# A change to a kernel

A Trainium2 kernel in raw Bass. Each change is traced through the code before it is run; then its result is given, and at the end why.

## The inputs

From the reference program:

~~~python
kernel_name = 'mk_xattn_seq_d1_seqx_r4_a8b0ba'
_drawn_inputs = setup_inputs
def setup_inputs(seed: int=0):
    np.random.seed(seed)
    _w = jnp.asarray
    def _rec_inputs():
        import jax
        import jax.numpy as jnp
        _rk = jax.random.key(seed)
        x = -0.0003929 + 0.9999 * jax.random.normal(jax.random.fold_in(_rk, 1), (1, 2048, 256), jnp.float32)
        _lenS = 2048 - jax.random.randint(jax.random.fold_in(_rk, 7), (1,), 0, max(1, 2048 // 4) + 1, jnp.int32)
        _lenS2 = 1601 - jax.random.randint(jax.random.fold_in(_rk, 8), (1,), 0, max(1, 1601 // 4) + 1, jnp.int32)
        _ctx_1024P = jax.random.normal(jax.random.fold_in(_rk, 11), (1, 16, 256), jnp.float32)
        _ctx_1024c = jax.random.dirichlet(jax.random.fold_in(_rk, 511), 0.3 * jnp.ones((16,), jnp.float32), (1, 1601))
        _ctx_1024t = jnp.einsum('bsk,bkd->bsd', _ctx_1024c, _ctx_1024P)
        _ctx_1024t = _ctx_1024t * jax.lax.rsqrt(jnp.mean(jnp.square(_ctx_1024t)) + 1e-12) * 0.953939
        ctx_1024 = 0.000227908 + 0.99994 * (_ctx_1024t + 0.3 * jax.random.normal(jax.random.fold_in(_rk, 611), (1, 1601, 256), jnp.float32))
        itok_BxS_0_255 = jax.random.randint(jax.random.fold_in(_rk, 12), (1, 2048), 0, 64, jnp.int32)
        return (x, ctx_1024, itok_BxS_0_255)
    x, ctx_1024, itok_BxS_0_255 = _rec_inputs()
    def _L0_xattn_setup():
        import jax, jax.numpy as jnp
        import numpy as np
        import math
        EPS_RMS = 1.1920929e-07
        EPS_DEN = 1e-06
        def rmsnorm(x, gamma):
            ms = jnp.mean(x * x, axis=-1, keepdims=True)
            return x * jax.lax.rsqrt(ms + EPS_RMS) * gamma
        key = jax.random.key(seed)
        ks = jax.random.split(key, 8)
        B, T, K, D = (4, 1024, 64, 256)
        x_tokens = jax.random.normal(ks[0], (B, T, D), dtype=jnp.float32)
        ctx = jax.random.normal(ks[1], (B, K, D), dtype=jnp.float32)
        idx = jnp.sort(jax.random.randint(ks[2], (B, T), 0, K), axis=-1)
        s = 1.0 / math.sqrt(D)
        Wq = jax.random.normal(ks[3], (D, D), dtype=jnp.float32) * s
        Wk = jax.random.normal(ks[4], (D, D), dtype=jnp.float32) * s
        Wv = jax.random.normal(ks[5], (D, D), dtype=jnp.float32) * s
        Wo = jax.random.normal(ks[6], (D, D), dtype=jnp.float32) * s
        return {'x_tokens': x_tokens, 'ctx': ctx, 'ctx_index_per_token': idx, 'gamma_q': jnp.ones((D,), jnp.float32), 'gamma_kv': jnp.ones((D,), jnp.float32), 'Wq': Wq, 'Wk': Wk, 'Wv': Wv, 'Wo': Wo}
    _L0_xattn_all = _L0_xattn_setup()
    _L0_xattn_in = {k: v for k, v in _L0_xattn_all.items() if k in ('gamma_q', 'gamma_kv', 'Wq', 'Wk', 'Wv', 'Wo')}
    del _L0_xattn_all
    return {'x': x, 'ctx_1024': ctx_1024, 'itok_BxS_0_255': itok_BxS_0_255, 'L0_xattn_gamma_q': _L0_xattn_in['gamma_q'], 'L0_xattn_gamma_kv': _L0_xattn_in['gamma_kv'], 'L0_xattn_Wq': _L0_xattn_in['Wq'], 'L0_xattn_Wk': _L0_xattn_in['Wk'], 'L0_xattn_Wv': _L0_xattn_in['Wv'], 'L0_xattn_Wo': _L0_xattn_in['Wo']}
def setup_inputs(seed=0):
    import zlib
    import numpy as np
    out = dict(_drawn_inputs(seed))
    spreads = {'L0_xattn_gamma_q': (1.0, 0.2), 'L0_xattn_gamma_kv': (1.0, 0.2)}
    factors = {}
    for name, (base, spread) in spreads.items():
        noise = np.random.default_rng([zlib.crc32(name.encode()), seed]).standard_normal(out[name].shape)
        drawn = base * np.exp(spread * noise) if base else spread * noise
        out[name] = jnp.asarray(drawn.astype(out[name].dtype))
    for name, factor in factors.items():
        out[name] = (out[name] * factor).astype(out[name].dtype)
    return out
~~~

## The kernel

This version passes the check below. Parts that the changes do not touch are left out, as marked.

~~~python
from contextlib import ExitStack
import numpy as np
import concourse.bass as bass
from concourse import mybir
F32 = mybir.dt.float32
F32R = mybir.dt.float32r
I32 = mybir.dt.int32
ALU = mybir.AluOpType
ACT = mybir.ActivationFunctionType
AX_X = mybir.AxisListType.X
P = 128
EPS_RMS = 1.1920929e-07
EPS_DEN = 1e-06
HEADS = 16
NEIGHBOURS = 3
KEYS = 1601
HALF = P // 2
BLOCKS = -(-(KEYS + 1) // HALF)
ALIAS = BLOCKS * HALF - 1
ROWS = BLOCKS * HALF + 2
def local_attention(nc, x, x_t, ctx, ctx_t, index_row, index_cols, gamma_q, gamma_kv, wq_t, wkv_t, wo_t, y):
    T, D = x.shape
    HD = D // HEADS
    C = D // P
    PAIR = 2 * P
    PAIRS = T // PAIR
    LAST = PAIRS - 1
    ND = NEIGHBOURS * D
    G = 2 * ND
    NH = 2 * NEIGHBOURS * HEADS
    BOUND = EPS_DEN * HD
    SQUARE_SCALE = (BOUND / D) ** 0.5
    with ExitStack() as stack:
        def sb(name, shape, dt=F32):
            return stack.enter_context(nc.sbuf_tensor(name, shape, dt))
        def sem(name):
            return stack.enter_context(nc.semaphore(name))
# ... lines 38 to 41 left out
        gkv = sb("gkv", [P, C])
# ... lines 43 to 52 left out
        cx = sb("cx", [P, NEIGHBOURS, D])
        cx_sq = sb("cx_sq", [P, D])
# ... lines 55 to 66 left out
        xt = sb("xt", [P, 2, C, PAIR])
        x_sq = sb("x_sq", [P, D])
        bound = sb("bound", [P, T // P])
        onehot = sb("onehot", [P, T], F32R)
        q = sb("q", [P, 2, 2, D])
        prod = sb("prod", [P, G])
        score = sb("score", [P, NH])
        weight = sb("weight", [P, NH])
        total = sb("total", [P, 2 * HEADS])
        total_b = sb("total_b", [P, 2 * HEADS])
        inverse = sb("inverse", [P, 2 * HEADS])
        weight_n = sb("weight_n", [P, NH])
        wv = sb("wv", [P, 2, G])
        part = sb("part", [P, 2, D])
        o = sb("o", [P, 2, 2, D])
        o_t = sb("o_t", [P, 2, C, PAIR])
        y_sb = sb("y_sb", [P, 2, 2, D])
        far_key = sb("far_key", [P, 1])
# ... lines 85 to 88 left out
        far_k = sb("far_k", [P, PAIRS, G])
        far_v = sb("far_v", [P, PAIRS, G])
        ps_k = stack.enter_context(nc.psum_tensor("ps_k", [P, G], F32))
        ps_v = stack.enter_context(nc.psum_tensor("ps_v", [P, G], F32))
        ps_qy = stack.enter_context(nc.psum_tensor("ps_qy", [P, 2, D], F32))
        ps_t = stack.enter_context(nc.psum_tensor("ps_t", [P, C, PAIR], F32))
        in_index_part = sem("in_index_part")
        in_cx = sem("in_cx")
        in_cx_t = sem("in_cx_t")
        in_index = sem("in_index")
        in_index_rest = sem("in_index_rest")
# ... lines 100 to 130 left out
        q_copied = sem("q_copied")
        bound_ready = sem("bound_ready")
        k_picked = sem("k_picked")
        v_picked = sem("v_picked")
        multiplied = sem("multiplied")
        scored = sem("scored")
        weighed = sem("weighed")
        totalled = sem("totalled")
        bounded = sem("bounded")
        inverted = sem("inverted")
        normalised = sem("normalised")
        v_weighed = sem("v_weighed")
        half_summed = sem("half_summed")
        summed = sem("summed")
# ... lines 145 to 147 left out
        y_copied = sem("y_copied")
# ... lines 149 to 162 left out
        far_rows_squared = sem("far_rows_squared")
# ... lines 164 to 176 left out
        far_k_joined = sem("far_k_joined")
        far_v_joined = sem("far_v_joined")
        near_steps = dict(tg=cx_tg_ready, squared=rows_squared, mean=mean_ready, root=root_ready,
                          root_inv=root_inv_ready, ratio=ratio_ready, root_2=root_2_ready, rescale=rescale_ready,
                          projected=projected, scaled=scaled_ready, rounded=rounded, table=table_ready)
        far_steps = dict(tg=far_cx_tg_ready, squared=far_rows_squared, mean=far_mean_ready, root=far_root_ready,
                         root_inv=far_root_inv_ready, ratio=far_ratio_ready, root_2=far_root_2_ready,
                         rescale=far_rescale_ready, projected=far_projected, scaled=far_scaled, rounded=far_rounded,
                         table=far_table_ready)
# ... lines 186 to 192 left out
        TABLE_STEPS = 2 * NEIGHBOURS
        FAR_LOADS = 3 * 16
        def reach(eng, semaphore, value):
            if not isinstance(value, int) or value > 0:
                eng.wait_ge(semaphore, value)
        BANK = 512
        last_t = ps_k[:, 0:D].rearrange("p (c t) -> p c t", c=C)
        last_y = [ps_k[:, BANK:BANK + D], ps_k[:, 2 * BANK:2 * BANK + D]]
        @block.sync
        def _(sp):
            sp.dma_start(index_part[:], index_cols).then_inc(in_index_part, 16)
            sp.dma_start(cx[0:HALF], ctx3[0:HALF]).then_inc(in_cx, 16)
            sp.dma_start(cx[HALF:P], ctx3[0:HALF]).then_inc(in_cx, 16)
            sp.dma_start(wkv[:, :, 0:D], wkv_t_tiles[:, :, 0:D]).then_inc(in_k, 16)
            sp.dma_start(wq[:], wq_t.rearrange("(c p) n -> p c n", p=P)).then_inc(in_q, 16)
            def load(p):
                if p >= 2:
                    sp.wait_ge(in_x[p % 2], 32 * (p // 2))
                    sp.wait_ge(q_ready, p - 1)
                sp.dma_start(xt[:, p % 2], x_t_tiles[:, :, p * PAIR:(p + 1) * PAIR]).then_inc(in_x[p % 2], 16)
                sp.dma_start(xs[:, 2 * p:2 * p + 2], x_tiles[:, 2 * p:2 * p + 2]).then_inc(in_x[p % 2], 16)
            def store(p):
                sp.wait_ge(finished, p + 1)
                sp.dma_start(y_tiles[:, 2 * p:2 * p + 2], xs[:, 2 * p:2 * p + 2]).then_inc(stored, 16)
            load(0)
            sp.dma_start(wkv[:, :, D:2 * D], wkv_t_tiles[:, :, D:2 * D]).then_inc(in_v, 16)
            load(1)
            sp.dma_start(index_all[:, PAIR:T], index_row[:, PAIR:T].broadcast_to([P, T - PAIR])).then_inc(in_index_rest, 16)
            sp.dma_start(wo[:], wo_t.rearrange("(c p) n -> p c n", p=P)).then_inc(in_o, 16)
            sp.wait_ge(beyond_ready, 1)
            is_beyond = sp.value_load(beyond[0:1, 0:1], min_val=0, max_val=1)
            with sp.If(is_beyond > 0):
                sp.wait_ge(in_cx, 32)
                sp.wait_ge(in_cx_t, 32)
                with sp.Fori(1, BLOCKS) as b:
                    sp.wait_ge(far_table_ready, (b - 1) * TABLE_STEPS + 1)
                    sp.dma_start(cx_t[:], ctx_t_tiles[:, :, bass.ds(b * HALF, HALF + 2)]).then_inc(far_in, 16)
                    sp.dma_start(cx[0:HALF], ctx3[bass.ds(b * HALF, HALF)]).then_inc(far_in, 16)
                    sp.dma_start(cx[HALF:P], ctx3[bass.ds(b * HALF, HALF)]).then_inc(far_in, 16)
                sp.wait_ge(far_table_ready, (BLOCKS - 1) * TABLE_STEPS + 1)
                sp.dma_start(cx_t[:], ctx_t_tiles[:, :, 0:HALF + 2]).then_inc(far_in, 16)
                sp.dma_start(cx[0:HALF], ctx3[0:HALF]).then_inc(far_in, 16)
                sp.dma_start(cx[HALF:P], ctx3[0:HALF]).then_inc(far_in, 16)
            for p in range(PAIRS):
                if p + 2 <= LAST:
                    load(p + 2)
                if p >= 1:
                    store(p - 1)
            for a in range(2):
                sp.wait_ge(last_finished, a + 1)
                n = 2 * LAST + a
                sp.dma_start(y_tiles[:, n], xs[:, n]).then_inc(stored, 16)
            sp.wait_ge(stored, 16 * (PAIRS + 1))
        @block.scalar
        def _(act):
            act.dma_start(cx_t[:], ctx_t_tiles[:, :, 0:HALF + 2]).then_inc(in_cx_t, 16)
            act.dma_start(gkv[:], gamma_kv).then_inc(in_cx_t, 16)
            act.dma_start(gq[:], gamma_q).then_inc(in_q, 16)
            act.dma_start(index_all[:, 0:PAIR], index_row[:, 0:PAIR].broadcast_to([P, PAIR])).then_inc(in_index, 16)
            def row_roots(arrived, count, steps, n):
                act.wait_ge(arrived, count)
                for j in range(NEIGHBOURS):
                    reach(act, steps["squared"], n * NEIGHBOURS + j)
                    nc.scalar.activation(cx_sq[:], cx[:, j], ACT.Square,
                                         accum_out=sums[:, j:j + 1]).then_inc(steps["squared"], 1)
                act.wait_ge(steps["mean"], n + 1)
                nc.scalar.activation(root[:], mean[:], ACT.Sqrt).then_inc(steps["root"], 1)
            def round_table(kv, steps, n):
                for j in range(NEIGHBOURS):
                    act.wait_ge(steps["scaled"], n * TABLE_STEPS + kv * NEIGHBOURS + j + 1)
                    nc.scalar.activation(table[:, kv, j * D:(j + 1) * D], scaled[:, kv, j * D:(j + 1) * D],
                                         ACT.Copy).then_inc(steps["rounded"], 1)
            act.wait_ge(beyond_ready, 1)
            is_beyond = act.value_load(beyond[0:1, 0:1], min_val=0, max_val=1)
            with act.If(is_beyond > 0):
                act.wait_ge(in_cx, 32)
                nc.scalar.activation(cx_sq[:, 0:1], cx[:, 0, 0:1], ACT.Square).then_inc(far_rows_squared, 1)
                with act.Fori(1, BLOCKS) as b:
                    row_roots(far_in, b * FAR_LOADS, far_steps, b - 1)
                    round_table(0, far_steps, b - 1)
                    round_table(1, far_steps, b - 1)
                act.wait_ge(far_in, BLOCKS * FAR_LOADS)
                act.wait_ge(far_rows_squared, 1 + (BLOCKS - 1) * NEIGHBOURS)
            row_roots(in_cx, 32, near_steps, 0)
            def squares(p):
                act.wait_ge(in_x[p % 2], 32 * (p // 2 + 1))
                for n in (2 * p, 2 * p + 1):
                    reach(act, bound_ready, n)
                    nc.scalar.activation(x_sq[:], xs[:, n], ACT.Square, scale=SQUARE_SCALE,
                                         accum_out=bound[:, n:n + 1]).then_inc(bound_ready, 1)
            def copy_q(p):
                act.wait_ge(q_ready, p + 1)
                reach(act, multiplied, p - 1)
                nc.scalar.activation(q[:, p % 2], ps_qy[:], ACT.Copy).then_inc(q_copied, 1)
            def copy_turned(p):
                act.wait_ge(turned, p + 1)
                reach(act, y_ready, p - 1)
                nc.scalar.activation(o_t[:, p % 2], ps_t[:], ACT.Copy).then_inc(turned_copied, 1)
            def copy_y(p):
                act.wait_ge(y_ready, p + 1)
                reach(act, finished, p - 1)
                nc.scalar.activation(y_sb[:, p % 2], ps_qy[:], ACT.Copy).then_inc(y_copied, 1)
            round_table(0, near_steps, 0)
            copy_q(0)
            squares(0)
            round_table(1, near_steps, 0)
            copy_q(1)
            squares(1)
            for p in range(PAIRS + 1):
                if p >= 2:
                    copy_y(p - 2)
                if 1 <= p <= LAST:
                    copy_turned(p - 1)
                if p + 2 <= LAST:
                    copy_q(p + 2)
                    squares(p + 2)
            act.wait_ge(last_turned, 1)
            nc.scalar.activation(o_t[:, LAST % 2, :, 0:P], ps_t[:, :, 0:P], ACT.Copy).then_inc(last_turned_copied[0], 1)
        @block.vector
        def _(dve):
            def scale_context(arrived, count, steps):
                dve.wait_ge(arrived, count)
                for c in range(C):
                    first = cx_t[:, c, 0:HALF]
                    around = bass.AP(tensor=first.tensor, offset=first.offset,
                                     ap=[first.ap[0], [1, NEIGHBOURS], [0, 2], [1, HALF]])
                    nc.vector.tensor_scalar(cx_tg[:, c], around, gkv[:, c:c + 1], None,
                                            ALU.mult).then_inc(steps["tg"], 1)
            def invert_norm(steps, n):
                dve.wait_ge(steps["squared"], (n + 1) * NEIGHBOURS + (steps is far_steps))
                nc.vector.tensor_scalar(mean[:], sums[:], 1.0 / D, EPS_RMS, ALU.mult, ALU.add).then_inc(steps["mean"], 1)
                dve.wait_ge(steps["root"], n + 1)
                nc.vector.reciprocal(root_inv[:], root[:]).then_inc(steps["root_inv"], 1)
                dve.wait_ge(steps["root_inv"], n + 1)
                nc.vector.tensor_tensor(ratio[:], mean[:], root_inv[:], ALU.mult).then_inc(steps["ratio"], 1)
                dve.wait_ge(steps["ratio"], n + 1)
                nc.vector.tensor_tensor(root_2[:], root[:], ratio[:], ALU.add).then_inc(steps["root_2"], 1)
                dve.wait_ge(steps["root_2"], n + 1)
                nc.vector.reciprocal(rescale[:], root_2[:]).then_inc(steps["rescale"], 1)
                dve.wait_ge(steps["rescale"], n + 1)
            def fill_table(kv, steps, n):
                ps = (ps_k, ps_v)[kv]
                first = n * TABLE_STEPS + kv * NEIGHBOURS
                for j in range(NEIGHBOURS):
                    dve.wait_ge(steps["projected"], n * 4 + kv * 2 + j // 2 + 1)
                    nc.vector.tensor_scalar(scaled[:, kv, j * D:(j + 1) * D], ps[:, j * D:(j + 1) * D],
                                            rescale[:, j:j + 1], 2.0, ALU.mult, ALU.mult).then_inc(steps["scaled"], 1)
                for j in range(NEIGHBOURS):
                    at = slice(j * D, (j + 1) * D)
                    dve.wait_ge(steps["rounded"], first + j + 1)
                    nc.vector.tensor_tensor(table[HALF:P, kv, at], scaled[HALF:P, kv, at],
                                            table[HALF:P, kv, at].bitcast(F32), ALU.subtract).then_inc(steps["table"], 1)
# ... lines 345 to 359 left out
            def find(first, end):
                nc.vector.tensor_scalar(onehot[:, first:end], index_all[:, first:end], key[:, 0:1], None,
                                        ALU.is_equal).then_inc(onehot_ready, 1)
            dve.wait_ge(beyond_ready, 1)
            is_beyond = dve.value_load(beyond[0:1, 0:1], min_val=0, max_val=1)
            with dve.If(is_beyond > 0):
# ... lines 366 to 374 left out
                with dve.Fori(1, BLOCKS) as b:
                    scale_context(far_in, b * FAR_LOADS, far_steps)
                    nc.vector.tensor_scalar(far_key[:], far_key[:], float(HALF), None, ALU.add).then_inc(far_key_ready, 1)
                    dve.wait_ge(far_key_ready, b + 1)
                    invert_norm(far_steps, b - 1)
                    fill_table(0, far_steps, b - 1)
                    fill_table(1, far_steps, b - 1)
                    with dve.Fori(0, PAIRS) as p:
                        pair_index = index_all[:, bass.ds(p * PAIR, PAIR)]
                        nc.vector.tensor_scalar(far_alias[:], pair_index, -1.0, ALIAS + 1.0, ALU.is_equal,
                                                ALU.mult).then_inc(far_alias_ready, 1)
                        dve.wait_ge(far_alias_ready, (b - 1) * PAIRS + p + 1)
                        nc.vector.scalar_tensor_tensor(out=far_index[:], in0=pair_index, scalar=KEYS + 1.0,
                                                       in1=far_alias[:], op0=ALU.min, op1=ALU.add).then_inc(far_index_ready, 1)
                        dve.wait_ge(far_index_ready, (b - 1) * PAIRS + p + 1)
                        nc.vector.tensor_scalar(far_onehot[:], far_index[:], far_key[:, 0:1], None,
                                                ALU.is_equal).then_inc(far_onehot_ready, 1)
                        dve.wait_ge(far_picked, (b - 1) * PAIRS + p + 1)
                        for far, ps in ((far_k, ps_k), (far_v, ps_v)):
                            at = far[:, bass.ds(p, 1)].rearrange("p a g -> p (a g)")
                            nc.vector.tensor_tensor(at, at, ps[:], ALU.add).then_inc(far_added, 1)
                dve.wait_ge(far_added, 1 + 2 * PAIRS * (BLOCKS - 1))
                dve.wait_ge(far_in, BLOCKS * FAR_LOADS)
            scale_context(in_cx_t, 32, near_steps)
            dve.wait_ge(in_q, 32)
            for c in range(C):
                nc.vector.tensor_scalar(wq[:, c], wq[:, c], gq[:, c:c + 1], None, ALU.mult).then_inc(wq_ready, 1)
            dve.wait_ge(in_index, 16)
            find(0, PAIR)
            invert_norm(near_steps, 0)
            fill_table(0, near_steps, 0)
            by_pair = "p (a j d) -> p a j d"
            def add_far(ps, far, p, before, count, done):
                with dve.If(is_beyond > 0):
                    dve.wait_ge(before, count)
                    nc.vector.tensor_tensor(ps[:], ps[:], far[:, p], ALU.add).then_inc(done, 1)
                    dve.wait_ge(done, p + 1)
            def score_keys(p):
                dve.wait_ge(k_picked, p + 1)
                dve.wait_ge(q_copied, p + 1)
                reach(dve, scored, p)
                add_far(ps_k, far_k, p, k_picked, p + 1, far_k_joined)
                nc.vector.tensor_tensor(prod[:].rearrange(by_pair, a=2, j=NEIGHBOURS),
                                        ps_k[:].rearrange(by_pair, a=2, j=NEIGHBOURS),
                                        q[:, p % 2].unsqueeze(2).to_broadcast([P, 2, NEIGHBOURS, D]),
                                        ALU.mult).then_inc(multiplied, 1)
                dve.wait_ge(multiplied, p + 1)
                reach(dve, weighed, p)
                nc.vector.tensor_reduce(score[:], prod[:].rearrange("p (n d) -> p n d", d=HD), AX_X,
                                        ALU.add).then_inc(scored, 1)
                dve.wait_ge(scored, p + 1)
                nc.vector.scalar_tensor_tensor(out=weight[:], in0=score[:], scalar=0.0, in1=score[:], op0=ALU.max,
                                               op1=ALU.mult).then_inc(weighed, 1)
                dve.wait_ge(weighed, p + 1)
                nc.vector.tensor_reduce(total[:].rearrange("p (a h) -> p a h", a=2),
                                        weight[:].rearrange("p (a j h) -> p a h j", a=2, j=NEIGHBOURS), AX_X,
                                        ALU.add).then_inc(totalled, 1)
                dve.wait_ge(totalled, p + 1)
                dve.wait_ge(bound_ready, 2 * p + 2)
                nc.vector.scalar_tensor_tensor(out=total_b[:].rearrange("p (a h) -> p a h", a=2),
                                               in0=bound[:, 2 * p:2 * p + 2].unsqueeze(2).to_broadcast([P, 2, HEADS]),
                                               scalar=BOUND * EPS_RMS,
                                               in1=total[:].rearrange("p (a h) -> p a h", a=2), op0=ALU.add,
                                               op1=ALU.max).then_inc(bounded, 1)
                dve.wait_ge(bounded, p + 1)
                nc.vector.reciprocal(inverse[:], total_b[:]).then_inc(inverted, 1)
                dve.wait_ge(inverted, p + 1)
                nc.vector.tensor_tensor(weight_n[:].rearrange("p (a j h) -> p a j h", a=2, j=NEIGHBOURS),
                                        weight[:].rearrange("p (a j h) -> p a j h", a=2, j=NEIGHBOURS),
                                        inverse[:].rearrange("p (a h) -> p a h", a=2).unsqueeze(2).to_broadcast([P, 2, NEIGHBOURS, HEADS]),
                                        ALU.mult).then_inc(normalised, 1)
            def weigh_values(p):
                dve.wait_ge(normalised, p + 1)
                dve.wait_ge(v_picked, p + 1)
                reach(dve, summed, p - 1)
                add_far(ps_v, far_v, p, v_picked, p + 1, far_v_joined)
                nc.vector.tensor_tensor(wv[:, p % 2].rearrange("p (n d) -> p n d", d=HD),
                                        ps_v[:].rearrange("p (n d) -> p n d", d=HD),
                                        weight_n[:].unsqueeze(2).to_broadcast([P, NH, HD]),
                                        ALU.mult).then_inc(v_weighed, 1)
            score_keys(0)
            fill_table(1, near_steps, 0)
            dve.wait_ge(in_index_rest, 16)
            find(PAIR, T)
            weigh_values(0)
            for p in range(1, PAIRS):
                score_keys(p)
                weigh_values(p)
            w = wv[:, LAST % 2].rearrange(by_pair, a=2, j=NEIGHBOURS)
            dve.wait_ge(v_weighed, PAIRS)
            dve.wait_ge(summed, LAST)
            dve.wait_ge(turned, LAST - 1)
            for a in range(2):
                nc.vector.tensor_tensor(part[:, a], w[:, a, 0], w[:, a, 1], ALU.add).then_inc(last_half_summed, 1)
                dve.wait_ge(last_half_summed, a + 1)
                nc.vector.tensor_tensor(o[:, LAST % 2, a], part[:, a], w[:, a, 2], ALU.add).then_inc(last_summed, 1)
            dve.wait_ge(last_turned, 2)
            nc.vector.tensor_copy(o_t[:, LAST % 2, :, P:PAIR], last_t[:]).then_inc(last_turned_copied[1], 1)
            for a in range(2):
                dve.wait_ge(last_y_ready, a + 1)
                n = 2 * LAST + a
                nc.vector.tensor_tensor(xs[:, n], xs[:, n], last_y[a], ALU.add).then_inc(last_finished, 1)
        @block.gpsimd
        def _(pool):
            nc.gpsimd.memset(ident[:], 0.0).then_inc(ident_zero, 1)
            nc.gpsimd.iota(key_int[:], [[0, 1]], base=0, channel_multiplier=1).then_inc(key_int_ready, 1)
            pool.wait_ge(ident_zero, 1)
            nc.gpsimd.affine_select(out=ident[:], in_=ident[:], compare_op=ALU.not_equal, fill=1.0, base=0,
                                    pattern=[[-1, P]], channel_multiplier=1).then_inc(ident_ready, 1)
            def sum_neighbours(p):
                pool.wait_ge(v_weighed, p + 1)
                reach(pool, summed, p)
                w = wv[:, p % 2].rearrange(by_pair_pool, a=2, j=NEIGHBOURS)
                nc.gpsimd.tensor_tensor(part[:], w[:, :, 0], w[:, :, 1], ALU.add).then_inc(half_summed, 1)
                pool.wait_ge(half_summed, p + 1)
                reach(pool, turned, p - 1)
                nc.gpsimd.tensor_tensor(o[:, p % 2], part[:], w[:, :, 2], ALU.add).then_inc(summed, 1)
            def add_x(p):
                pool.wait_ge(y_copied, p + 1)
                nc.gpsimd.tensor_tensor(xs[:, 2 * p:2 * p + 2], xs[:, 2 * p:2 * p + 2], y_sb[:, p % 2],
                                        ALU.add).then_inc(finished, 1)
            by_pair_pool = "p (a j d) -> p a j d"
            for p in range(PAIRS + 1):
                if 1 <= p <= LAST:
                    sum_neighbours(p - 1)
                if p >= 2:
                    add_x(p - 2)
        @block.tensor
        def _(pe):
            def project_context(kv, steps, n):
                ps = (ps_k, ps_v)[kv]
                pe.wait_ge(steps["tg"], (n + 1) * C)
                for j in range(NEIGHBOURS):
                    for c in range(C):
                        rows = cx_tg[:, c, j].rearrange("p a v -> p (a v)")
                        last = nc.tensor.matmul(ps[:, j * D:(j + 1) * D], rows, wkv[:, c, kv * D:(kv + 1) * D],
                                                start=c == 0, stop=c == C - 1)
                    if j > 0:
                        last.then_inc(steps["projected"], 1)
            def pick(ps, onehots, kv):
                for a in range(2):
                    at = a * ND
                    while at < (a + 1) * ND:
                        end = min((a + 1) * ND, (at // BANK + 1) * BANK)
                        last = nc.tensor.matmul(ps[:, at:end], onehots[:, a * P:(a + 1) * P],
                                                table[:, kv, at - a * ND:end - a * ND], start=True, stop=True)
                        at = end
                return last
            def project_q(p):
                pe.wait_ge(in_x[p % 2], 32 * (p // 2 + 1))
                if p == 0:
                    pe.wait_ge(wq_ready, C)
                reach(pe, q_copied, p)
                reach(pe, y_copied, p - 3)
                for a in range(2):
                    for c in range(C):
                        last = nc.tensor.matmul(ps_qy[:, a], xt[:, p % 2, c, a * P:(a + 1) * P], wq[:, c],
                                                start=c == 0, stop=c == C - 1)
                last.then_inc(q_ready, 1)
            def pick_keys(p):
                pe.wait_ge(onehot_ready, 1 if p == 0 else 2)
                reach(pe, multiplied, p)
                pick(ps_k, onehot[:, p * PAIR:(p + 1) * PAIR], 0).then_inc(k_picked, 1)
            def pick_values(p):
                reach(pe, v_weighed, p)
                pick(ps_v, onehot[:, p * PAIR:(p + 1) * PAIR], 1).then_inc(v_picked, 1)
            def turn(p):
                pe.wait_ge(summed, p + 1)
                reach(pe, turned_copied, p)
                for a in range(2):
                    for c in range(C):
                        last = nc.tensor.transpose(ps_t[:, c, a * P:(a + 1) * P], o[:, p % 2, a, c * P:(c + 1) * P], ident[:])
                last.then_inc(turned, 1)
            def project_out(p):
                pe.wait_ge(turned_copied, p + 1)
                pe.wait_ge(q_copied, min(p + 4, PAIRS))
                reach(pe, y_copied, p)
                if p == 0:
                    pe.wait_ge(in_o, 16)
                for a in range(2):
                    for c in range(C):
                        last = nc.tensor.matmul(ps_qy[:, a], o_t[:, p % 2, c, a * P:(a + 1) * P], wo[:, c],
                                                start=c == 0, stop=c == C - 1)
                last.then_inc(y_ready, 1)
# ... lines 559 to 564 left out
            with pe.If(is_beyond > 0):
                pe.wait_ge(in_v, 16)
                with pe.Fori(1, BLOCKS) as b:
                    pe.wait_ge(far_added, (b - 1) * (2 * PAIRS) + 1)
                    project_context(0, far_steps, b - 1)
                    project_context(1, far_steps, b - 1)
                    with pe.Fori(0, PAIRS) as p:
                        pe.wait_ge(far_table_ready, b * TABLE_STEPS + 1)
                        pe.wait_ge(far_onehot_ready, (b - 1) * PAIRS + p + 1)
                        pe.wait_ge(far_added, ((b - 1) * PAIRS + p) * 2 + 1)
                        pick(ps_k, far_onehot, 0)
                        pick(ps_v, far_onehot, 1).then_inc(far_picked, 1)
                pe.wait_ge(far_added, 1 + 2 * PAIRS * (BLOCKS - 1))
            project_context(0, near_steps, 0)
            project_q(0)
            pe.wait_ge(table_ready, NEIGHBOURS)
            pick_keys(0)
            pe.wait_ge(in_v, 16)
            project_context(1, near_steps, 0)
            project_q(1)
            pe.wait_ge(table_ready, TABLE_STEPS)
            pick_values(0)
            for p in range(PAIRS):
                if p >= 2:
                    project_out(p - 2)
                if p + 1 <= LAST:
                    pick_keys(p + 1)
                if 1 <= p <= LAST:
                    turn(p - 1)
                if p + 2 <= LAST:
                    project_q(p + 2)
                if p + 1 <= LAST:
                    pick_values(p + 1)
            project_out(LAST - 1)
            pe.wait_ge(turned_copied, LAST)
            pe.wait_ge(multiplied, PAIRS)
            for a in range(2):
                pe.wait_ge(last_summed, a + 1)
                for c in range(C):
                    to = ps_t[:, c, 0:P] if a == 0 else last_t[:, c]
                    last = nc.tensor.transpose(to, o[:, LAST % 2, a, c * P:(c + 1) * P], ident[:])
                last.then_inc(last_turned, 1)
# ... lines 607 to 612 left out
def kernel(x, ctx_1024, itok_BxS_0_255, L0_xattn_gamma_q, L0_xattn_gamma_kv, L0_xattn_Wq, L0_xattn_Wk, L0_xattn_Wv,
# ... lines 614 to 636 left out
    args = {n: nc.dram_tensor(n, a.shape, mybir.dt.from_np(a.dtype), kind="ExternalInput").ap()
            for n, a in arrays.items()}
    y = nc.dram_tensor("y", x[0].shape, F32, kind="ExternalOutput").ap()
# ... lines 640 to 643 left out
~~~

## The check

Each version is built for the chip and then run in the instruction-level simulator with its race detector on. The run must end, and the outputs must be finite and agree with the reference within bounds. A version can fail by a data race, a semaphore race, a deadlock, NaN or inf, wrong values, a read of memory that it has not written, or a refusal by the build. The simulator fills memory that was never written with NaN and refuses most reads of bytes that still belong to an earlier tile.

## Change 1, to the kernel above

~~~diff
--- before.py
+++ after.py
@@ -70,12 +70,13 @@
         onehot = sb("onehot", [P, T], F32R)
         q = sb("q", [P, 2, 2, D])
         prod = sb("prod", [P, G])
-        score = sb("score", [P, NH])
+        score = sb("score", [P, 2, NH])
+        positive = sb("positive", [P, NH])
         weight = sb("weight", [P, NH])
         total = sb("total", [P, 2 * HEADS])
         total_b = sb("total_b", [P, 2 * HEADS])
         inverse = sb("inverse", [P, 2 * HEADS])
-        weight_n = sb("weight_n", [P, NH])
+        weight_n = sb("weight_n", [P, 2, NH])
         wv = sb("wv", [P, 2, G])
         part = sb("part", [P, 2, D])
         o = sb("o", [P, 2, 2, D])
@@ -134,6 +135,7 @@
         v_picked = sem("v_picked")
         multiplied = sem("multiplied")
         scored = sem("scored")
+        clipped = sem("clipped")
         weighed = sem("weighed")
         totalled = sem("totalled")
         bounded = sem("bounded")
@@ -196,8 +198,10 @@
             if not isinstance(value, int) or value > 0:
                 eng.wait_ge(semaphore, value)
         BANK = 512
-        last_t = ps_k[:, 0:D].rearrange("p (c t) -> p c t", c=C)
-        last_y = [ps_k[:, BANK:BANK + D], ps_k[:, 2 * BANK:2 * BANK + D]]
+        last_t = ps_v[:, 0:D].rearrange("p (c t) -> p c t", c=C)
+        last_y = [ps_v[:, BANK:BANK + D], ps_v[:, 2 * BANK:2 * BANK + D]]
+        def values_bank(p):
+            return ps_k if p == LAST else ps_v
         @block.sync
         def _(sp):
             sp.dma_start(index_part[:], index_cols).then_inc(in_index_part, 16)
@@ -233,11 +237,10 @@
                 sp.dma_start(cx_t[:], ctx_t_tiles[:, :, 0:HALF + 2]).then_inc(far_in, 16)
                 sp.dma_start(cx[0:HALF], ctx3[0:HALF]).then_inc(far_in, 16)
                 sp.dma_start(cx[HALF:P], ctx3[0:HALF]).then_inc(far_in, 16)
-            for p in range(PAIRS):
-                if p + 2 <= LAST:
-                    load(p + 2)
-                if p >= 1:
-                    store(p - 1)
+            for p in range(2, PAIRS):
+                load(p)
+            for p in range(LAST):
+                store(p)
             for a in range(2):
                 sp.wait_ge(last_finished, a + 1)
                 n = 2 * LAST + a
@@ -252,7 +255,7 @@
             def row_roots(arrived, count, steps, n):
                 act.wait_ge(arrived, count)
                 for j in range(NEIGHBOURS):
-                    reach(act, steps["squared"], n * NEIGHBOURS + j)
+                    reach(act, steps["squared"], n * NEIGHBOURS + j + (steps is far_steps))
                     nc.scalar.activation(cx_sq[:], cx[:, j], ACT.Square,
                                          accum_out=sums[:, j:j + 1]).then_inc(steps["squared"], 1)
                 act.wait_ge(steps["mean"], n + 1)
@@ -265,8 +268,8 @@
             act.wait_ge(beyond_ready, 1)
             is_beyond = act.value_load(beyond[0:1, 0:1], min_val=0, max_val=1)
             with act.If(is_beyond > 0):
-                act.wait_ge(in_cx, 32)
-                nc.scalar.activation(cx_sq[:, 0:1], cx[:, 0, 0:1], ACT.Square).then_inc(far_rows_squared, 1)
+                act.wait_ge(in_cx_t, 32)
+                nc.scalar.activation(cx_sq[:, 0:1], gkv[:, 0:1], ACT.Square).then_inc(far_rows_squared, 1)
                 with act.Fori(1, BLOCKS) as b:
                     row_roots(far_in, b * FAR_LOADS, far_steps, b - 1)
                     round_table(0, far_steps, b - 1)
@@ -292,17 +295,26 @@
                 act.wait_ge(y_ready, p + 1)
                 reach(act, finished, p - 1)
                 nc.scalar.activation(y_sb[:, p % 2], ps_qy[:], ACT.Copy).then_inc(y_copied, 1)
+            def weigh(p):
+                act.wait_ge(scored, 2 * p + 2)
+                reach(act, weighed, p)
+                nc.scalar.activation(positive[:], score[:, p % 2], ACT.Relu).then_inc(clipped, 1)
+                act.wait_ge(clipped, p + 1)
+                reach(act, normalised, p)
+                nc.scalar.activation(weight[:], positive[:], ACT.Square).then_inc(weighed, 1)
             round_table(0, near_steps, 0)
             copy_q(0)
             squares(0)
             round_table(1, near_steps, 0)
             copy_q(1)
             squares(1)
-            for p in range(PAIRS + 1):
-                if p >= 2:
-                    copy_y(p - 2)
-                if 1 <= p <= LAST:
-                    copy_turned(p - 1)
+            for p in range(PAIRS + 3):
+                if 1 <= p <= PAIRS:
+                    weigh(p - 1)
+                if p >= 4:
+                    copy_y(p - 4)
+                if 3 <= p <= LAST + 2:
+                    copy_turned(p - 3)
                 if p + 2 <= LAST:
                     copy_q(p + 2)
                     squares(p + 2)
@@ -404,31 +416,37 @@
             invert_norm(near_steps, 0)
             fill_table(0, near_steps, 0)
             by_pair = "p (a j d) -> p a j d"
-            def add_far(ps, far, p, before, count, done):
+            def join_far(p):
                 with dve.If(is_beyond > 0):
-                    dve.wait_ge(before, count)
-                    nc.vector.tensor_tensor(ps[:], ps[:], far[:, p], ALU.add).then_inc(done, 1)
-                    dve.wait_ge(done, p + 1)
-            def score_keys(p):
+                    if p <= LAST:
+                        dve.wait_ge(k_picked, p + 1)
+                        nc.vector.tensor_tensor(ps_k[:], ps_k[:], far_k[:, p], ALU.add).then_inc(far_k_joined, 1)
+                        dve.wait_ge(far_k_joined, p + 1)
+                    if p >= 2:
+                        dve.wait_ge(v_picked, p - 1)
+                        ps = values_bank(p - 2)
+                        nc.vector.tensor_tensor(ps[:], ps[:], far_v[:, p - 2], ALU.add).then_inc(far_v_joined, 1)
+                        dve.wait_ge(far_v_joined, p - 1)
+            def multiply_keys(p):
                 dve.wait_ge(k_picked, p + 1)
                 dve.wait_ge(q_copied, p + 1)
-                reach(dve, scored, p)
-                add_far(ps_k, far_k, p, k_picked, p + 1, far_k_joined)
+                reach(dve, scored, 2 * p)
                 nc.vector.tensor_tensor(prod[:].rearrange(by_pair, a=2, j=NEIGHBOURS),
                                         ps_k[:].rearrange(by_pair, a=2, j=NEIGHBOURS),
                                         q[:, p % 2].unsqueeze(2).to_broadcast([P, 2, NEIGHBOURS, D]),
                                         ALU.mult).then_inc(multiplied, 1)
+            def sum_heads(p, a):
                 dve.wait_ge(multiplied, p + 1)
-                reach(dve, weighed, p)
-                nc.vector.tensor_reduce(score[:], prod[:].rearrange("p (n d) -> p n d", d=HD), AX_X,
+                reach(dve, clipped, p - 1)
+                nc.vector.tensor_reduce(score[:, p % 2, a * NH // 2:(a + 1) * NH // 2],
+                                        prod[:, a * ND:(a + 1) * ND].rearrange("p (n d) -> p n d", d=HD), AX_X,
                                         ALU.add).then_inc(scored, 1)
-                dve.wait_ge(scored, p + 1)
-                nc.vector.scalar_tensor_tensor(out=weight[:], in0=score[:], scalar=0.0, in1=score[:], op0=ALU.max,
-                                               op1=ALU.mult).then_inc(weighed, 1)
+            def sum_weights(p):
                 dve.wait_ge(weighed, p + 1)
                 nc.vector.tensor_reduce(total[:].rearrange("p (a h) -> p a h", a=2),
                                         weight[:].rearrange("p (a j h) -> p a h j", a=2, j=NEIGHBOURS), AX_X,
                                         ALU.add).then_inc(totalled, 1)
+            def bound_total(p):
                 dve.wait_ge(totalled, p + 1)
                 dve.wait_ge(bound_ready, 2 * p + 2)
                 nc.vector.scalar_tensor_tensor(out=total_b[:].rearrange("p (a h) -> p a h", a=2),
@@ -436,35 +454,60 @@
                                                scalar=BOUND * EPS_RMS,
                                                in1=total[:].rearrange("p (a h) -> p a h", a=2), op0=ALU.add,
                                                op1=ALU.max).then_inc(bounded, 1)
+            def invert_total(p):
                 dve.wait_ge(bounded, p + 1)
                 nc.vector.reciprocal(inverse[:], total_b[:]).then_inc(inverted, 1)
+            def normalise(p):
                 dve.wait_ge(inverted, p + 1)
-                nc.vector.tensor_tensor(weight_n[:].rearrange("p (a j h) -> p a j h", a=2, j=NEIGHBOURS),
+                reach(dve, v_weighed, 2 * p - 2)
+                nc.vector.tensor_tensor(weight_n[:, p % 2].rearrange("p (a j h) -> p a j h", a=2, j=NEIGHBOURS),
                                         weight[:].rearrange("p (a j h) -> p a j h", a=2, j=NEIGHBOURS),
                                         inverse[:].rearrange("p (a h) -> p a h", a=2).unsqueeze(2).to_broadcast([P, 2, NEIGHBOURS, HEADS]),
                                         ALU.mult).then_inc(normalised, 1)
-            def weigh_values(p):
+            def weigh_values(p, a):
                 dve.wait_ge(normalised, p + 1)
                 dve.wait_ge(v_picked, p + 1)
                 reach(dve, summed, p - 1)
-                add_far(ps_v, far_v, p, v_picked, p + 1, far_v_joined)
-                nc.vector.tensor_tensor(wv[:, p % 2].rearrange("p (n d) -> p n d", d=HD),
-                                        ps_v[:].rearrange("p (n d) -> p n d", d=HD),
-                                        weight_n[:].unsqueeze(2).to_broadcast([P, NH, HD]),
+                nc.vector.tensor_tensor(wv[:, p % 2, a * ND:(a + 1) * ND].rearrange("p (n d) -> p n d", d=HD),
+                                        values_bank(p)[:, a * ND:(a + 1) * ND].rearrange("p (n d) -> p n d", d=HD),
+                                        weight_n[:, p % 2, a * NH // 2:(a + 1) * NH // 2].unsqueeze(2).to_broadcast([P, NH // 2, HD]),
                                         ALU.mult).then_inc(v_weighed, 1)
-            score_keys(0)
-            fill_table(1, near_steps, 0)
-            dve.wait_ge(in_index_rest, 16)
-            find(PAIR, T)
-            weigh_values(0)
-            for p in range(1, PAIRS):
-                score_keys(p)
-                weigh_values(p)
+            for p in range(PAIRS):
+                join_far(p)
+                multiply_keys(p)
+                sum_heads(p, 0)
+                if p >= 1:
+                    sum_weights(p - 1)
+                sum_heads(p, 1)
+                if p == 0:
+                    fill_table(1, near_steps, 0)
+                    dve.wait_ge(in_index_rest, 16)
+                    find(PAIR, T)
+                if p >= 1:
+                    bound_total(p - 1)
+                if p >= 2:
+                    weigh_values(p - 2, 0)
+                if p >= 1:
+                    invert_total(p - 1)
+                if p >= 2:
+                    weigh_values(p - 2, 1)
+                if p >= 1:
+                    normalise(p - 1)
+            join_far(LAST + 1)
+            weigh_values(LAST - 1, 0)
+            sum_weights(LAST)
+            weigh_values(LAST - 1, 1)
+            bound_total(LAST)
+            invert_total(LAST)
+            normalise(LAST)
+            join_far(LAST + 2)
+            weigh_values(LAST, 0)
+            weigh_values(LAST, 1)
             w = wv[:, LAST % 2].rearrange(by_pair, a=2, j=NEIGHBOURS)
-            dve.wait_ge(v_weighed, PAIRS)
             dve.wait_ge(summed, LAST)
             dve.wait_ge(turned, LAST - 1)
             for a in range(2):
+                dve.wait_ge(v_weighed, 2 * LAST + a + 1)
                 nc.vector.tensor_tensor(part[:, a], w[:, a, 0], w[:, a, 1], ALU.add).then_inc(last_half_summed, 1)
                 dve.wait_ge(last_half_summed, a + 1)
                 nc.vector.tensor_tensor(o[:, LAST % 2, a], part[:, a], w[:, a, 2], ALU.add).then_inc(last_summed, 1)
@@ -482,7 +525,7 @@
             nc.gpsimd.affine_select(out=ident[:], in_=ident[:], compare_op=ALU.not_equal, fill=1.0, base=0,
                                     pattern=[[-1, P]], channel_multiplier=1).then_inc(ident_ready, 1)
             def sum_neighbours(p):
-                pool.wait_ge(v_weighed, p + 1)
+                pool.wait_ge(v_weighed, 2 * p + 2)
                 reach(pool, summed, p)
                 w = wv[:, p % 2].rearrange(by_pair_pool, a=2, j=NEIGHBOURS)
                 nc.gpsimd.tensor_tensor(part[:], w[:, :, 0], w[:, :, 1], ALU.add).then_inc(half_summed, 1)
@@ -494,9 +537,9 @@
                 nc.gpsimd.tensor_tensor(xs[:, 2 * p:2 * p + 2], xs[:, 2 * p:2 * p + 2], y_sb[:, p % 2],
                                         ALU.add).then_inc(finished, 1)
             by_pair_pool = "p (a j d) -> p a j d"
-            for p in range(PAIRS + 1):
-                if 1 <= p <= LAST:
-                    sum_neighbours(p - 1)
+            for p in range(LAST + 2):
+                if p < LAST:
+                    sum_neighbours(p)
                 if p >= 2:
                     add_x(p - 2)
         @block.tensor
@@ -525,7 +568,7 @@
                 if p == 0:
                     pe.wait_ge(wq_ready, C)
                 reach(pe, q_copied, p)
-                reach(pe, y_copied, p - 3)
+                reach(pe, y_copied, p - 5)
                 for a in range(2):
                     for c in range(C):
                         last = nc.tensor.matmul(ps_qy[:, a], xt[:, p % 2, c, a * P:(a + 1) * P], wq[:, c],
@@ -536,8 +579,11 @@
                 reach(pe, multiplied, p)
                 pick(ps_k, onehot[:, p * PAIR:(p + 1) * PAIR], 0).then_inc(k_picked, 1)
             def pick_values(p):
-                reach(pe, v_weighed, p)
-                pick(ps_v, onehot[:, p * PAIR:(p + 1) * PAIR], 1).then_inc(v_picked, 1)
+                if p == LAST:
+                    pe.wait_ge(multiplied, PAIRS)
+                else:
+                    reach(pe, v_weighed, 2 * p)
+                pick(values_bank(p), onehot[:, p * PAIR:(p + 1) * PAIR], 1).then_inc(v_picked, 1)
             def turn(p):
                 pe.wait_ge(summed, p + 1)
                 reach(pe, turned_copied, p)
@@ -547,7 +593,7 @@
                 last.then_inc(turned, 1)
             def project_out(p):
                 pe.wait_ge(turned_copied, p + 1)
-                pe.wait_ge(q_copied, min(p + 4, PAIRS))
+                pe.wait_ge(q_copied, min(p + 6, PAIRS))
                 reach(pe, y_copied, p)
                 if p == 0:
                     pe.wait_ge(in_o, 16)
@@ -585,19 +631,23 @@
             pe.wait_ge(table_ready, TABLE_STEPS)
             pick_values(0)
             for p in range(PAIRS):
-                if p >= 2:
-                    project_out(p - 2)
+                if p >= 4:
+                    project_out(p - 4)
                 if p + 1 <= LAST:
                     pick_keys(p + 1)
-                if 1 <= p <= LAST:
-                    turn(p - 1)
+                if p >= 3:
+                    turn(p - 3)
                 if p + 2 <= LAST:
                     project_q(p + 2)
-                if p + 1 <= LAST:
-                    pick_values(p + 1)
+                if p >= 2:
+                    pick_values(p - 1)
+            pick_values(LAST)
+            for p in (LAST - 3, LAST - 2):
+                project_out(p)
+                turn(p + 1)
             project_out(LAST - 1)
             pe.wait_ge(turned_copied, LAST)
-            pe.wait_ge(multiplied, PAIRS)
+            pe.wait_ge(v_weighed, 2 * LAST)
             for a in range(2):
                 pe.wait_ge(last_summed, a + 1)
                 for c in range(C):
~~~

### Trace

1. The hunks in order:
   - `score` and `weight_n` gain a slot dimension, and `positive` and the semaphore `clipped` are new.
   - `last_t`/`last_y` move from `ps_k` to `ps_v`, and `values_bank(LAST)` is `ps_k`.
   - SP issues loads 2..7, then stores 0..6.
   - Far-row squares get a count offset, and the far dummy Square reads `gkv`.
   - ACT gains `weigh` (Relu, Square), with later `copy_y`/`copy_turned`.
   - DVE is split into half steps; `scored` and `v_weighed` now count two per pair.
   - Pool trip numbers are shifted.
   - PE delays `project_out`, `turn` and `pick_values`, with new counts on `y_copied` and `q_copied`.

2. Sizes: T=2048 and PAIR=256 give PAIRS=8, LAST=7; ND=768, G=1536, NH=96. `ps_k` and `ps_v` hold three 2 KiB banks each, `ps_qy` and `ps_t` one each: eight in all, unchanged. SBUF grows by 3 × 384 = 1152 bytes, a small amount. The declarations at 38–66 are partly left out, so no exact total can be formed.

3. Legality. `a * NH // 2` gives 0 and 48, ending at 48 and 96. Each half reduces [P,48,16] into [P,48], and the `weight_n` half broadcasts to [P,48,16]. Relu and Square run on ACT over SBUF. The Trainium skill's ScalarE page lists Relu among functions and says cheap ones sit in every table set. relu(s)² equals max(s,0)·s, so the values are kept.

4. Are score slots reused safely? `sum_heads(2,·)` writes slot 0 after `clipped >= 1`, which is `weigh(0)`'s Relu. Trip 7 waits `clipped >= 6`, which is `weigh(5)`, same slot. `weigh(p)` waits `scored, 2 * p + 2`, both halves. `multiply_keys(p)` waits `scored >= 2p` before overwriting `prod`. Closed.

5. `positive`: Relu waits `weighed >= p`, and Square waits `clipped >= p+1`. `weight`: Square waits `normalised >= p`; normalise(p-1) itself follows inverted, bounded and totalled, so the reduce's read is over too. Closed.

6. Same-engine DVE hazards. The Trainium skill's VectorE page warns that the DRAIN does not make a same-engine read-after-write safe, so each link needs a wait.
   - `sum_weights` → `bound_total`: `totalled`. `bound_total` → `invert_total`: `bounded`. `invert_total` → `normalise`: `inverted`. `normalise` → `weigh_values`: `normalised`.
   - Overwrite of `inverse` by invert_total(p): weigh_values(p-1,0) just before it waits `normalised >= p`; in the tail, weigh_values(6,0) waits 7 before invert_total(7). For p=0 there is no older reader.
   - `total` and `total_b`: the earlier `bounded` and `inverted` waits cover their readers.

7. `weight_n`: normalise(p) overwrites the slot of p-2 and waits `v_weighed >= 2p-2`, both halves of p-2. For p=7 that is 12. `wv`: weigh_values(p) waits `summed >= p-1`, and Pool waits `v_weighed >= 2p+2`. Closed.

8. `ps_v` and `ps_k`. pick_values(p) waits `v_weighed >= 2p`: p=1 waits 2, p=6 waits 12. pick_values(7) writes `ps_k` after `multiplied >= 8`; no later key read exists. The tail writes `ps_v` after `v_weighed >= 14`, pair 6's last half, while weigh_values(7) reads `ps_k`, so no bank is shared. The final projection at 607–612 is left out; `last_y` names banks 1 and 2 of `ps_v`, apart from `last_t` in bank 0.

9. `ps_qy` is shared by q and output. PE at trip 4: project_out(0) follows project_q(5), so `q_copied >= 6` is the right count. project_q(6) follows project_out(0) and waits `y_copied >= 1`; project_q(7) waits 2. project_out(2) waits `q_copied >= 8`, and `min(p + 6, PAIRS)` caps there. Counts agree.

10. Does any cycle form at the start? DVE trip 0 scores pair 0 before `fill_table(1)`. ACT needs copy_q(0), squares(0), then round_table(1), with no weigh before it. PE: pick_keys(0), project_context(1), project_q(1), pick_values(0) after table 6. ACT trip 0 copy_q(2) needs PE trip 0, which needs `multiplied >= 1`. DVE trip 1 needs weighed 1, ACT trip 1. All advance.

11. Middle trip. PE 3: turn(0) needs summed 1, Pool sum 0, v_weighed 2, DVE trip 2; pick_values(2) needs v_weighed 4, DVE trip 3, which needs k_picked 4 and v_picked 2 from PE 2. PE 4: project_out(0) needs turned_copied 1 and q_copied 6, both ACT 3, whose weigh(2) needs scored 6 and normalised 2, DVE 2. ACT 4 takes copy_y(0) and copy_turned(1) before copy_q(6), and PE 4 yields them in that order. No cycle.

12. End. PE 7: project_out(3), turn(4), pick_values(6) after v_weighed 12 from DVE trip 7. Then pick_values(7). DVE: weigh_values(6,0), sum_weights(7) needs weighed 8, ACT 8's first step, after copy_turned(4). ACT 8's copy_y(4) meets project_out(4); turn(5) needs summed 6. turn(6) needs sum 6, v_weighed 14. ACT 9 and 10 finish copy_turned(6) and copy_y(6). copy_y(6) needs finished 5, add_x(4), placed after sum 6. Tail `turned >= 6` is turn(5). All reached.

13. Pool `range(LAST + 2)`: sums 0..6, adds 0..6. `y_sb` waits `finished >= p-1`, `o` waits `turned >= p-1`, `o_t` waits `y_ready >= p-1`, each two pairs back. Tail halves wait v_weighed 15 and 16.

14. SP: load(7) needs `q_ready >= 6`, project_q(5), whose `y_copied` count is 0. No store is needed for it. Stores number 7 + 2 = 9, matching `16 * (PAIRS + 1)`. Each load waits for its predecessor on the same `in_x`, so counts do not mix.

15. Far branch. Input indices lie in 0..63; the computation of `beyond` is left out. If taken: the dummy Square reads `gkv` after `in_cx_t >= 32`; the offset waits 1 then 2, matching the seed increment. The removed `in_cx` wait remains on SP before far loads. join_far(p) counts are p+1 and p-1, each awaited.

16. Weighing: the riskiest access is pick_values(7) into `ps_k` with the tail in `ps_v`, closed by `pe.wait_ge(multiplied, PAIRS)` and `pe.wait_ge(v_weighed, 2 * LAST)`. No fault was found on the printed lines; the version is expected to pass, with residual doubt on the omitted lines.

Verdict before the run: it passes the check (chance of passing: 90 in 100).

### Result

The version passed the check.

## Why change 1 passed

A near version failed with a data race:

~~~text
PsumBankConflict: PSUM bank conflict (core 0): DVE READ(ps_v) and the earlier PE WRITE(ps_v) both use PSUM bank 3, partitions 0-31, and nothing orders them: the earlier instruction is PE instruction #142 and engine DVE is only synchronized with PE instructions through #141.
Prior Instruction I-1264 :  PE Matmult wait:S[v_weighed]>=12 out=[dt.float32@ps_v_set:[[1536, 128], [1, 512]]] in=[dt.float32r@table_set+768:[[1536, 128], [1, 512]], dt.float32r@onehot_set+1536:[[2048, 128], [1, 128]]] start_tensor_calc=True stop_tensor_calc=True tile_size=(128, 128) tile_position=(0, 0) 
[cut]
~~~

From that version to this one:

~~~diff
--- before.py
+++ after.py
@@ -256,5 +256,5 @@
                 act.wait_ge(arrived, count)
                 for j in range(NEIGHBOURS):
-                    reach(act, steps["squared"], n * NEIGHBOURS + j)
+                    reach(act, steps["squared"], n * NEIGHBOURS + j + (steps is far_steps))
                     nc.scalar.activation(cx_sq[:], cx[:, j], ACT.Square,
                                          accum_out=sums[:, j:j + 1]).then_inc(steps["squared"], 1)
@@ -269,6 +269,6 @@
             is_beyond = act.value_load(beyond[0:1, 0:1], min_val=0, max_val=1)
             with act.If(is_beyond > 0):
-                act.wait_ge(in_cx, 32)
-                nc.scalar.activation(cx_sq[:, 0:1], cx[:, 0, 0:1], ACT.Square).then_inc(far_rows_squared, 1)
+                act.wait_ge(in_cx_t, 32)
+                nc.scalar.activation(cx_sq[:, 0:1], gkv[:, 0:1], ACT.Square).then_inc(far_rows_squared, 1)
                 with act.Fori(1, BLOCKS) as b:
                     row_roots(far_in, b * FAR_LOADS, far_steps, b - 1)
@@ -640,8 +640,7 @@
                 if p + 2 <= LAST:
                     project_q(p + 2)
-                if p == LAST:
-                    pick_values(LAST)
                 if p >= 2:
                     pick_values(p - 1)
+            pick_values(LAST)
             for p in (LAST - 3, LAST - 2):
                 project_out(p)
~~~

The riskiest place is the counter `v_picked`. `weigh_values(p, a)` waits `dve.wait_ge(v_picked, p + 1)`, which names pair p only if PE issues the picks in pair order. The change gives the last pair another bank, `values_bank(LAST)` being `ps_k`, and another wait, `multiplied`. Nothing in memory then forces that pick to come last.

In the passing version, trip 7 runs `pick_values(p - 1)` for pair 6. `pick_values(LAST)` stands after the loop, so count 7 means pair 6 has been picked into `ps_v` and count 8 means pair 7 into `ps_k`.

The near version issued `pick_values(LAST)` first. Its increment made the count 7 while pair 6 was still unpicked. DVE, waiting for 7 in `weigh_values(LAST - 1, 0)`, could read `ps_v` during the write.

The message fits. The PE write waits `S[v_weighed]>=12` and reads `onehot_set+1536`, which is 6 × 256, so pair 6. DVE is synchronized only through PE #141, likely the last matmul for pair 7. The DVE instruction is cut, so naming `weigh_values(LAST - 1, 0)` is likely, not certain.

The deciding rule comes from the code: a counted wait names the nth increment, not a pair. The Trainium skill's PSUM page adds that engines sharing a bank and quadrant need ordering.

On a chip. No chip run of this version is shown, and a pass in the simulator leaves that open.

The trace in hindsight. Step 12 came nearest the deciding order, with "pick_values(6) after v_weighed 12 from DVE trip 7. Then pick_values(7)". It used that order to exclude a cycle and did not join it to the `v_picked` count that DVE waits on. Step 8 checked bank reuse only, so the real risk was closed in part.

The pass settles, for the simulator, the doubt in step 8 over the omitted final projection, and the SBUF total that step 2 could not form. Step 15 rests on the left-out computation of `beyond`; whether the far branch ran is not shown, so its new lines may be not run.

To carry over. When a change sends one iteration's output to another bank and gives it its own wait, check that producers sharing one counting semaphore still issue in the order that the consumer's counts assume.
